# Two gated feed-forward layers with layer norm and low-rank terms

A Trainium2 kernel in raw Bass, and a series of changes to it. Each change is traced through the code, then its result is given.

The kernel takes 2048 tokens in four blocks of 512 and runs two gated feed-forward layers, each followed by a normalisation. The main weights arrive by DMA, ACT copies them to a float32r high part, Pool subtracts to get the low part, and PE sums three products (high by high, high by low, low by high) in PSUM. The first layer streams its weights through a five-slot ring and stores its normalised result in `x1`. The second layer works in two halves of two blocks: in each of eleven trips the two `pair` calls use `banks[0]` to `banks[3]` and `banks[4]` to `banks[7]`, DVE folds the gated products, `down_2` multiplies them by `w2h` and `w2l`, and `take_out` adds the residual. Each engine runs its own instruction stream, and only counting semaphores (`then_inc` against `wait_ge`) order one stream against another.

## The inputs

The reference program's inputs, by name, type and shape:

~~~text
L0_attn_x: float32 [2, 1024, 1024]
L0_attn_w_gate: float32 [2752, 1024]
L0_attn_w_up: float32 [2752, 1024]
L0_attn_w_down: float32 [1024, 2752]
L0_ffn_w1q: float32 [2752, 256]
L0_ffn_a1: float32 [2, 1024]
L0_ffn_b1: float32 [2752, 2]
L0_ffn_w3q: float32 [2752, 256]
L0_ffn_a3: float32 [2, 1024]
L0_ffn_b3: float32 [2752, 2]
L0_ffn_w2q: float32 [1024, 688]
L0_ffn_a2: float32 [2, 2752]
L0_ffn_b2: float32 [1024, 2]
~~~

## The kernel

This version passes the check below. Parts that the changes do not touch are left out, as marked.

~~~python
from contextlib import ExitStack
import concourse.bass as bass
from concourse import mybir
F32 = mybir.dt.float32
F32R = mybir.dt.float32r
I8 = mybir.dt.int8
I32 = mybir.dt.int32
ALU = mybir.AluOpType
ACT = mybir.ActivationFunctionType
AX = mybir.AxisListType
P = 128
TOK, H, I = 2048, 1024, 2752
TB = 512
NB = TOK // TB
NT = TB // P
KH = H // P
CW = 512
NJ = -(-I // CW)
LAST_W = I - (NJ - 1) * CW
EW = 344
KEEP_FROM = I // 2
NC = -(-I // P)
LAST_ROWS = (I - (NC - 2) * P) // 2
RING = 5
SETS = [list(range(4 * j, min(4 * j + 4, NC))) for j in range(NJ)]
ROUNDS = 6
BIG = 1.0e30
EPS = 1e-5
NP = 2 * NC
assert NP == (NJ - 1) * KH + KH // 2
Y_ROWS = NT * H // TB
YC = NC - Y_ROWS
D_ORDER = list(range(NC - 3, YC - 1, -1)) + [NC - 1, NC - 2] + list(range(YC - 1, -1, -1))
Q4 = 4
HQ = H // Q4
KQ = HQ // P
IQ = I // Q4
CQ = -(-IQ // P)
LASTQ = IQ - (CQ - 1) * P
HALF = P // 2
PAIR = HALF + LASTQ
R = 2
LORA = 0.5
STEPS = (CQ - 1) * Q4 + Q4 // 2
IB = (CQ - 1) * Q4 * P + Q4 // 2 * PAIR
LR = 96
NW2 = 2 * CQ
UP = 32
QUAD = (0, UP, 2 * UP, 3 * UP)
LX = QUAD[-1] + 3 * R
PAIRS = STEPS // 2
FOLDS = 2 * CQ
def rows_in(c):
    return P if c < NC - 2 else LAST_ROWS
def first_in(c):
    return c * P if c < NC - 1 else I - LAST_ROWS
def width(j):
    return CW if j < NJ - 1 else LAST_W
def pieces_in(j):
    return KH if j < NJ - 1 else KH // 2
def parts(j, i):
    return (i,) if j < NJ - 1 else (2 * i, 2 * i + 1)
def piece_cols(n):
    return CW if n < KH * (NJ - 1) else 2 * LAST_W
def gate_at(b):
    return 0 if b == 0 else 2 * NP + 3 * NP * (b - 1)
def up_at(b):
    return NP if b == 0 else gate_at(b) + 2 * NP
def down_at(b):
    return gate_at(b + 1) + (NP if b < NB - 1 else 0)
LAST_D = down_at(NB - 1)
USED2 = LAST_D + NP
def rows_of(c):
    return P if c < CQ - 1 else PAIR
def steps_of(c):
    return Q4 if c < CQ - 1 else Q4 // 2
def number(h, p, bb):
    return 2 * PAIRS * h + 2 * p + bb
def ends(p):
    return p % 2 == 1 or p == PAIRS - 1
def place(m):
    c = m // Q4
    return c, m - Q4 * c, rows_of(c)
class Steps:
    def __init__(self, eng, sem):
        self.eng, self.sem, self.base, self.n, self.outer = eng, sem, 0, 0, []
    def mark(self, ins):
        ins.then_inc(self.sem, 1)
        self.n += 1
        return self
    def done(self):
        self.eng.wait_ge(self.sem, self.base + self.n)
    def done_apart(self, passed):
        self.done()
        self.eng.sem_inc(passed, 1)
    def loop(self, i, per):
        self.outer.append((self.base, self.n))
        self.base, self.n = self.base + self.n + i * per, 0
    def end(self, per, count):
        assert self.n == per, (self.n, per)
        base, n = self.outer.pop()
        self.base, self.n = base, n + per * count
def program(nc, xT, xtok, wg, wu, wd, w13, w2, a13, a2, b1, b3, b2, out):
    x1 = nc.dram_tensor("x1", (NB, P, NT, H), F32, kind="Internal").ap()
    with ExitStack() as ctx:
        def sem(name):
            return ctx.enter_context(nc.semaphore(name))
        def bank(name):
            return ctx.enter_context(nc.psum_tensor(name, [P, 512], F32))
        room = 212600
        arena = ctx.enter_context(nc.sbuf_tensor("arena", [P, room], I8))
        start = nc.sbuf_base - room if nc.sbuf_base >= room else 0
        at = {"next": start}
        def sb(name, shape, dt, size, offset=None):
            n = size
            for d in shape[1:]:
                n *= d
            o = at["next"] if offset is None else offset
            if offset is None:
                at["next"] = -(-(o + n) // 32) * 32
                assert at["next"] <= start + room, (name, at["next"] - start)
            at[name] = o
            return nc.alloc_sbuf_tensor_at(name, shape, dt, offset=o)
# ... lines 124 to 165 left out
        def put(name, shape, dt):
            n = 4
            for d in shape[1:]:
                n *= d
            o = over["at"]
            over["at"] = -(-(o + n) // 32) * 32
            return sb(name, shape, dt, 4, offset=o)
        w2h = put("w2h", [P, CQ, H], F32R)
        b13 = put("b13", [P, IB], F32R)
        b2s = put("b2s", [P, H], F32R)
# ... lines 176 to 180 left out
        over["at"] = at["xTh"]
        w2l = put("w2l", [P, CQ, H], F32R)
        w2_in_place = sb("w2_in_place", [P, CQ, H], F32, 4, offset=at["w2l"])
        xa = put("xa", [P, 2, H], F32)
        assert over["at"] <= at["wh"]
        over["at"] = at["hTh"]
        xsh = put("xsh", [P, 2, KQ, TB], F32R)
        xsl = put("xsl", [P, 2, KQ, TB], F32R)
        lx = put("lx", [P, 2, TB], F32R)
        acc = put("acc", [P, 2, R, TB], F32)
        accl = sb("accl", [P, 2, R, TB], F32R, 4, offset=at["acc"])
        assert over["at"] <= at["y"]
        over["at"] = at["hTl"]
        hq0h = put("hq0h", [P, CQ, TB], F32R)
        hq0l = put("hq0l", [P, CQ, TB], F32R)
        hq1h = put("hq1h", [P, CQ, TB], F32R)
        w13l = put("w13l", [P, 2, 2, 512], F32R)
        assert over["at"] <= at["xTh"]
        over["at"] = at["wh"]
        hq1l = put("hq1l", [P, CQ, TB], F32R)
        w13h = put("w13h", [P, 2, 2, 512], F32R)
        assert over["at"] <= at["sgn"]
        hqh, hql = (hq0h, hq1h), (hq0l, hq1l)
        fold = (sb("fold0", [P, CQ, TB], F32, 4, offset=at["hq0l"]), sb("fold1", [P, CQ, TB], F32, 4, offset=at["hq1l"]))
        w13_in_place = sb("w13_in_place", [P, 2, 2, 512], F32, 4, offset=at["w13l"])
        ya = (sb("ya0", [P, 2, H], F32, 4, offset=at["w13l"]), sb("ya1", [P, 2, H], F32, 4, offset=at["w13h"]))
        over["at"] = at["sgn"]
        x1T = put("x1T", [P, 2, KH, P], F32)
        xf = put("xf", [P, KQ, P], F32)
        assert over["at"] <= at["junkd"]
        over["at"] = at["sgn"]
        sg = put("sg", [P, 2, TB], F32)
        h2 = put("h2", [P, 2, TB], F32)
        over["at"] = at["sgn"]
        braw = put("braw", [P, IB], F32)
        assert over["at"] <= at["ident"]
        over["at"] = at["junkd"]
        acch = put("acch", [P, R, TB], F32R)
        assert over["at"] <= at["ident"]
        over["at"] = at["scr"]
        t2s = put("t2s", [P, TB], F32R)
        rest = put("rest", [P, TB], F32)
        sel = put("sel", [P, R, LR], F32R)
        assert over["at"] <= at["mags"]
        halves = sb("halves", [P, KH // 2, P], F32, 4, offset=at["rest"])
        b2raw = sb("b2raw", [P, H], F32, 4, offset=at["t2s"])
        def down_done(name, h):
            c = (at[name] - at[h]) // (TB * 4)
            assert c <= YC
            return LAST_D + 2 * (NC - c)
        def y_tile(b, t):
            return ya[t // 2][:, t % 2, :] if b % 2 == 0 else y[:, t, :]
        banks = [bank(f"bank{i}") for i in range(8)]
        raw_in = [sem(f"raw_in{i}") for i in range(RING)]
        w13_in = [[sem(f"w13_in{i}{w}") for w in range(2)] for i in range(2)]
        x_raw = [sem(f"x_raw{i}") for i in range(KH)]
        x_hi, x_lo = sem("x_hi"), sem("x_lo")
        w2_raw = [sem(f"w2_raw{i}") for i in range(NW2)]
        w2_hi, w2_lo = sem("w2_hi"), sem("w2_lo")
        hi_done, lo_done, pe_used = sem("hi_done"), sem("lo_done"), sem("pe_used")
        g_done, g_freed = sem("g_done"), sem("g_freed")
        u0_copied, w0_ready = sem("u0_copied"), sem("w0_ready")
        u_done, u_freed = sem("u_done"), sem("u_freed")
        t_done, t_hi, t_lo = sem("t_done"), sem("t_hi"), sem("t_lo")
        d_done, d_evac = sem("d_done"), sem("d_evac")
        probe, signs = sem("probe"), sem("signs")
        flag_ready = sem("flag_ready")
        x_in, ve_ready, rstd_ready, nb_ready, norm_done, x1_out = (
            sem("x_in"), sem("ve_ready"), sem("rstd_ready"), sem("nb_ready"), sem("norm_done"), sem("x1_out"))
        xa_in = [sem(f"xa_in{i}") for i in range(2)]
        small_in, b_zero, b_in, b_ready, split_ready, sel_ready = (
            sem("small_in"), sem("b_zero"), sem("b_in"), sem("b_ready"), sem("split_ready"), sem("sel_ready"))
        l_fold = sem("l_fold")
        w13_hi, w13_lo, w13_used = sem("w13_hi"), sem("w13_lo"), sem("w13_used")
        x1t_done, x1t_ready, t1_done, l_ready = sem("x1t_done"), sem("x1t_ready"), sem("t1_done"), sem("l_ready")
        gg_done, uu_done, s_done, h_done, f_done = (
            sem("gg_done"), sem("uu_done"), sem("s_done"), sem("h_done"), sem("f_done"))
        acc_ready, t2_done, t2_ready = sem("acc_ready"), sem("t2_done"), sem("t2_ready")
        qh_done, ql_done, e_done, e_evac, out_done = (
            sem("qh_done"), sem("ql_done"), sem("e_done"), sem("e_evac"), sem("out_done"))
        y_in = [sem(f"y_in{i}") for i in range(2)]
        passed_dve, passed_pool, passed_pe, passed_sp = (
            sem("passed_dve"), sem("passed_pool"), sem("passed_pe"), sem("passed_sp"))
        exact_s = sem("exact_s")
        consts, dve_s, act_s, pool_s = sem("consts"), sem("dve_s"), sem("act_s"), sem("pool_s")
        block = ctx.enter_context(nc.Block())
        FRONT, BACK = slice(0, NT - 1), slice(NT - 1, NT)
        def ring(n, cols=CW):
            return slice(n % RING * CW, n % RING * CW + cols)
        def in_chunk(j, t):
            o = NT * CW * j + t * width(j)
            return slice(o, o + width(j))
        def cols(j):
            return slice(j * CW, j * CW + width(j))
        @block.sync
        def _(sp):
            def load(n, src, cols, rows=P):
                if n >= RING:
                    sp.wait_ge(pe_used, n - RING + 1)
                sp.sem_inc(passed_sp, 1)
                sp.dma_start(w_in_place[0:rows, ring(n, cols)], src).then_inc(raw_in[n % RING], 16)
            def load_gu(w, base, i):
                load(base + i, w[i, :, 0:piece_cols(i)], piece_cols(i))
# ... lines 284 to 294 left out
            def load_up(b):
                for i in range(NP):
                    load_gu(wu, up_at(b), i)
            def load_d(b, d):
                c, n = D_ORDER[d // 2], d % 2
                load(down_at(b) + d, wd[first_in(c):first_in(c) + rows_in(c), n * 512:(n + 1) * 512], CW, rows_in(c))
            def x_tiles(b):
                sp.wait_ge(pe_used, down_at(b) + 2 * Y_ROWS)
                sp.sem_inc(passed_sp, 1)
                sp.dma_start(y[:, :, :], xtok[b, :, :, :]).then_inc(x_in, 16)
# ... lines 305 to 319 left out
            def load_small():
                sp.wait_ge(t_done, NC * NB)
                sp.dma_start(a13s[:, :, :], a13).then_inc(small_in, 16)
                sp.dma_start(a2raw[:, :, :], a2).then_inc(small_in, 16)
# ... lines 324 to 332 left out
            def load_xa(b, t):
                sp.wait_ge(x1_out, 16 * NT * (b + 1))
                i = NT * b + t
                if i >= 2:
                    sp.sem_inc(passed_sp, 1)
                    sp.wait_ge(x1t_done, i - 1)
                sp.sem_inc(passed_sp, 1)
                sp.dma_start(xa[:, i % 2, :], x1[b, :, t, :]).then_inc(xa_in[i % 2], 16)
            def load_13(h, p):
                n = PAIRS * h + p
                if n >= 2:
                    sp.wait_ge(w13_used, n - 1)
                else:
                    sp.wait_ge(pe_used, LAST_D + 2 * Y_ROWS)
                if h and p < 2:
                    sp.sem_inc(passed_sp, 1)
                    sp.wait_ge(out_done, 16 * NT * (2 * h - 1))
                for w in range(2):
                    sp.sem_inc(passed_sp, 1)
                    sp.dma_start(w13_in_place[:, n % 2, w, :], w13[p, w, :, :]).then_inc(w13_in[n % 2][w], 16)
            def load_y(b):
                if b % 2 == 0:
                    sp.wait_ge(w13_used, PAIRS * (b // 2 + 1))
                    sp.sem_inc(passed_sp, 1)
                    for i in range(2):
                        sp.dma_start(ya[i][:, :, :], x1[b, :, 2 * i:2 * i + 2, :]).then_inc(y_in[0], 16)
                else:
                    if b == 1:
                        sp.wait_ge(x1_out, 16 * NT * NB)
                    else:
                        sp.wait_ge(out_done, 16 * NT * (b - 1))
                    sp.sem_inc(passed_sp, 1)
                    sp.dma_start(y[:, :, :], x1[b, :, :, :]).then_inc(y_in[1], 16)
            for d in range(NP):
                if d == 5:
# ... lines 368 to 398 left out
        def _(pool):
# ... lines 400 to 407 left out
            def less(hi, lo, landed, done):
                nc.gpsimd.tensor_tensor(lo, landed, hi.bitcast(F32), ALU.subtract).then_inc(done, 1)
            def low(n, hi, lo, landed):
                pool.wait_ge(hi_done, n + 1)
                less(hi, lo, landed, lo_done)
            def low_gu(base, i):
                s = ring(base + i, piece_cols(i))
                low(base + i, wh[:, s], wl[:, s], w_in_place[:, s])
            def low_x(b, k):
                pool.wait_ge(x_hi, KH * b + k + 1)
                less(xTh[:, k, :], xTl[:, k, :], x_in_place[:, k, :], x_lo)
            def low_d(b, d):
                n, rows = down_at(b) + d, rows_in(D_ORDER[d // 2])
                s = ring(n)
                low(n, wh[0:rows, s], wl[0:rows, s], w_in_place[0:rows, s])
            def gate_times_up(j, t):
                w = w0[:, in_chunk(j, t)]
                pool.wait_ge(u0_copied, 4 * j + t + 1)
                nc.gpsimd.tensor_tensor(w, w, s0[:, in_chunk(j, t)], ALU.mult).then_inc(w0_ready, 1)
# ... lines 427 to 433 left out
            def inv_std(n, whole=slice(0, NT)):
                pool.wait_ge(ve_ready, n + 1)
                nc.gpsimd.tensor_tensor(rstd[:, whole], ve[:, whole], mhalf[:, whole], ALU.pow).then_inc(rstd_ready, 1)
# ... lines 437 to 457 left out
                    def fill(part, value):
                        nonlocal filled
                        nc.gpsimd.memset(part, value).then_inc(pool_s, 1)
                        filled += 1
                        pool.wait_ge(pool_s, filled)
# ... lines 463 to 480 left out
            def low_13(h, p):
                n = PAIRS * h + p
                for w in range(2):
                    pool.wait_ge(w13_hi, 2 * n + w + 1)
                    less(w13h[:, n % 2, w, :], w13l[:, n % 2, w, :], w13_in_place[:, n % 2, w, :], w13_lo)
            def low_q(h, c, bb):
                rows = rows_of(c)
                pool.wait_ge(qh_done, FOLDS * h + 2 * c + bb + 1)
                nc.gpsimd.tensor_tensor(hql[bb][0:rows, c, :], fold[bb][0:rows, c, :], hqh[bb][0:rows, c, :].bitcast(F32),
                                        ALU.subtract).then_inc(ql_done, 1)
            def pairs(h):
                for p in range(PAIRS):
                    if p < PAIRS - 1:
                        low_13(h, p + 1)
                    if h == 0 and p == 3:
                        inv_std(NB - 1)
                    if p and ends(p - 1):
                        low_q(h, (p - 1) // 2, 1)
                    if ends(p):
                        low_q(h, p // 2, 0)
                low_q(h, CQ - 1, 1)
            low_13(0, 0)
            pairs(0)
            inv_std(NB)
            low_13(1, 0)
            inv_std(NB + 1)
            pairs(1)
            inv_std(NB + 2)
            inv_std(2 * NB - 1, FRONT)
            inv_std(2 * NB, BACK)
        @block.scalar
        def _(act):
            st = Steps(act, act_s)
            def high(landed, count, hi, piece):
                act.wait_ge(landed, count)
                nc.scalar.copy(hi, piece).then_inc(hi_done, 1)
            def high_ring(n, cols, rows=P):
                high(raw_in[n % RING], 16 * (n // RING + 1), wh[0:rows, ring(n, cols)], w_in_place[0:rows, ring(n, cols)])
            def high_gu(base, i):
                high_ring(base + i, piece_cols(i))
            def high_d(b, d):
                high_ring(down_at(b) + d, CW, rows_in(D_ORDER[d // 2]))
            def high_x(b, k):
                act.wait_ge(x_raw[k], 16 * b + 16)
                nc.scalar.copy(xTh[:, k, :], x_in_place[:, k, :]).then_inc(x_hi, 1)
# ... lines 526 to 583 left out
            def norm_tile(t, whole):
                nc.scalar.activation(whole, whole, ACT.Identity, scale=rstd[:, t:t + 1],
                                     bias=nbias[:, t:t + 1]).then_inc(norm_done, 1)
            def send_tile(n, t, whole, dst, sent):
                act.wait_ge(norm_done, NT * n + t + 1)
                act.dma_start(dst, whole).then_inc(sent, 16)
            def norm_x1(b, t):
                norm_tile(t, y[:, t, :])
                send_tile(b, t, y[:, t, :], x1[b, :, t, :], x1_out)
            def norm_out(b, t):
                norm_tile(t, y_tile(b, t))
                send_tile(NB + b, t, y_tile(b, t), out[b, :, t, :], out_done)
# ... lines 596 to 602 left out
            def up_0(i):
                high_gu(NP, i)
                if i % KH == 2 and i >= KH:
                    copy_u(i // KH - 1)
# ... lines 607 to 650 left out
                    turned(NB - 1, NJ - 1, 1)
                if d == 29:
                    act.wait_ge(b_in, 16 * 18)
                    nc.scalar.mul(b13[0:LX, :], braw[0:LX, :], LORA).then_inc(b_ready, 1)
                    nc.scalar.mul(b2s[0:LR, :], b2raw[0:LR, :], LORA).then_inc(b_ready, 1)
                if d >= NP - NW2 - 2 and d < NP - 2:
                    e = d - (NP - NW2 - 2)
                    if e == 0:
                        act.wait_ge(t_done, NC * NB)
                    c, sl, rows = e // 2, slice((e % 2) * 512, (e % 2 + 1) * 512), rows_of(e // 2)
                    act.wait_ge(w2_raw[e], 16)
                    nc.scalar.copy(w2h[0:rows, c, sl], w2_in_place[0:rows, c, sl]).then_inc(w2_hi, 1)
            def high_13(h, p):
                n = PAIRS * h + p
                for w in range(2):
                    act.wait_ge(w13_in[n % 2][w], 16 * (n // 2 + 1))
                    if n == 0 and w == 0:
                        act.wait_ge(pe_used, USED2)
                    nc.scalar.copy(w13h[:, n % 2, w, :], w13_in_place[:, n % 2, w, :]).then_inc(w13_hi, 1)
            def turned_x(i):
                act.wait_ge(x1t_done, i + 1)
                if i >= 2:
                    act.wait_ge(t1_done, i - 1)
                    act.wait_ge(l_fold, i - 1)
                for n in range(2):
                    bank = banks[4 * (i % 2) + 2 * n] if i < 2 * NT else banks[5 + n]
                    nc.scalar.copy(x1T[:, i % 2, 4 * n:4 * n + 4, :].rearrange("p k t -> p (k t)"), bank[:, :])\
                        .then_inc(x1t_ready, 1)
            def high_q(h, c, bb):
                rows = rows_of(c)
                act.wait_ge(f_done, FOLDS * h + 2 * c + bb + 1)
                nc.scalar.copy(hqh[bb][0:rows, c, :], fold[bb][0:rows, c, :]).then_inc(qh_done, 1)
            def pairs(h):
                for p in range(PAIRS):
                    if p < PAIRS - 1:
                        high_13(h, p + 1)
                    rows = rows_of(p // 2)
                    for bb in range(2):
                        s = number(h, p, bb)
                        if p == bb == 0:
                            act.wait_ge(l_fold, 2 * NT * (h + 1))
                        for i in range(2):
                            act.wait_ge(gg_done, 2 * s + i + 1)
                            if s:
                                act.wait_ge(h_done, 2 * s + i - 1)
                            nc.scalar.activation(sg[0:rows, i, :], banks[4 * (s % 2) + 2 * i][0:rows, :], ACT.Silu)\
                                .then_inc(s_done, 1)
                        if bb == 1 and ends(p):
                            high_q(h, p // 2, 0)
                        if bb == 0 and p and ends(p - 1):
                            high_q(h, (p - 1) // 2, 1)
                        if p in (4, 5):
                            if p == 4 and bb == 0:
                                act.wait_ge(nb_ready, (NB, NB + 2)[h])
                            t = 2 * (p - 4) + bb
                            if h == 0:
                                norm_x1(NB - 1, t)
                            else:
                                norm_out(1, t)
                high_q(h, CQ - 1, 1)
            def second(b):
                for t in range(NT):
                    if b + 2 < NB:
                        turned_x(NT * (b + 2) + t)
                    if b % 2 and t < 2:
                        if t == 0:
                            act.wait_ge(nb_ready, NB + b)
                        norm_out(b - 1, 2 * t)
                        norm_out(b - 1, 2 * t + 1)
                if b == 1:
                    high_13(1, 0)
            for i in range(2 * NT):
                turned_x(i)
                if i == 1:
                    high_13(0, 0)
            pairs(0)
            second(0)
            second(1)
            pairs(1)
            second(2)
            second(3)
            for n, tiles in ((2 * NB - 1, range(NT - 1)), (2 * NB, (NT - 1,))):
                act.wait_ge(nb_ready, n + 1)
                for t in tiles:
                    norm_out(NB - 1, t)
        @block.vector
        def _(dve):
            st = Steps(dve, dve_s)
            es = Steps(dve, exact_s)
            EXACT = 2 + 31 * (5 + NT) + NT + 1 + NT * (1 + 7 * (I // EW))
            V = nc.vector
# ... lines 742 to 744 left out
            def step(ins):
                st.mark(ins)
# ... lines 747 to 761 left out
            def say_probe():
                st.done()
                V.tensor_scalar(negt[:], tc[:, 0, :], -1.0, None, ALU.mult).then_inc(probe, 1)
            def count(b, r):
                say_probe()
                for t in (0, 1):
                    step(V.tensor_scalar(junkd[:, :], v[:, t, :], tc[:, 0, t:t + 1], None, ALU.is_lt, ALU.add,
                                         accum_out=tc[:, 1, t:t + 1]))
                    st.done()
                dve.wait_ge(signs, ROUNDS * b + r + 1)
                step(V.tensor_tensor(sadd[:], ssum[:, :, 0], ssum[:, :, 1], ALU.add))
                st.done()
                step(V.tensor_scalar(sadd[:], sadd[:], -0.5, I / 2 - 0.25, ALU.mult, ALU.add))
                st.done()
                step(V.tensor_scalar(tc[:, 1, 2:4], sadd[:], 12582912.0, -12582912.0, ALU.add, ALU.add))
                st.done()
            def search(b, meanwhile=None):
# ... lines 779 to 807 left out
                Q = I // 2
# ... lines 809 to 832 left out
                st.done()
                V.tensor_reduce(flag[0:1, 0:1], scr[0:1, 64:96], AX.X, ALU.max).then_inc(flag_ready, 1)
                if meanwhile is not None:
                    meanwhile()
# ... lines 837 to 893 left out
            def take_down(b1):
                dve.wait_ge(x_in, 16 * (b1 + 1))
                for n in range(2):
                    for t in range(NT):
# ... lines 898 to 901 left out
                        s = y[:, t, n * 512:(n + 1) * 512]
                        V.tensor_tensor(s, banks[2 * t + n][:, :], s, ALU.add).then_inc(d_evac, 1)
                dve.wait_ge(d_evac, 8 * (b1 + 1))
            def norm_sums(n, tile, tiles=range(NT), whole=slice(0, NT)):
                for t in tiles:
                    for i in range(2):
                        step(V.bn_stats(stats[:, t, i, :], tile(t)[:, i * 512:(i + 1) * 512]))
                    st.done_apart(passed_dve)
                    step(V.bn_aggr(mv[:, t, :], stats[:, t, :, :].rearrange("p n s -> p (n s)")))
                if tiles[-1] == whole.stop - 1:
                    st.done()
                    if n:
                        dve.wait_ge(norm_done, NT * min(n, 2 * NB - 1))
                        dve.sem_inc(passed_dve, 1)
                    V.tensor_scalar(ve[:, whole], mv[:, whole, 1], EPS, None, ALU.add).then_inc(ve_ready, 1)
            def norm_bias(n, whole=slice(0, NT)):
                dve.wait_ge(rstd_ready, n + 1)
                V.scalar_tensor_tensor(out=nbias[:, whole], in0=mv[:, whole, 0], scalar=-1.0, in1=rstd[:, whole], op0=ALU.mult,
                                       op1=ALU.mult).then_inc(nb_ready, 1)
# ... lines 921 to 979 left out
            dve.wait_ge(split_ready, 1)
            step(V.tensor_scalar(braw[0:LX, :], braw[0:LX, :], split_b[0:LX, 0:1], None, ALU.mult))
            st.done()
            V.scalar_tensor_tensor(out=b13[0:LX, :], in0=b13[0:LX, :].bitcast(F32), scalar=split_b[0:LX, 1:2],
                                   in1=braw[0:LX, :], op0=ALU.mult, op1=ALU.add).then_inc(b_ready, 1)
            V.scalar_tensor_tensor(out=b2s[64:LR, :], in0=b2raw[64:LR, :], scalar=LORA,
                                   in1=b2s[64:LR, :].bitcast(F32), op0=ALU.mult, op1=ALU.subtract).then_inc(b_ready, 1)
            dve.wait_ge(b_ready, 4)
            take_down(NB - 1)
            def fold_x(b, t):
                i = NT * b + t
                dve.wait_ge(x1t_ready, 2 * (i + 1))
                if b >= 2 and t == 0:
                    dve.wait_ge(uu_done, 4 * PAIRS)
                st.done()
                V.tensor_tensor(halves[:], x1T[:, i % 2, 0:KH // 2, :], x1T[:, i % 2, KH // 2:KH, :], ALU.add).then_inc(l_fold, 1)
                dve.wait_ge(l_fold, i + 1)
                step(V.tensor_tensor(xf[:], halves[:, 0:KQ, :], halves[:, KQ:2 * KQ, :], ALU.add))
                st.done()
                tt = slice(t * P, (t + 1) * P)
                step(V.tensor_copy(xsh[:, b % 2, :, tt], xf[:]))
                st.done()
                step(V.tensor_tensor(xsl[:, b % 2, :, tt], xf[:], xsh[:, b % 2, :, tt].bitcast(F32), ALU.subtract))
            def low_rank_x(b):
                dve.wait_ge(t1_done, NT * (b + 1))
                bank, x = banks[(1, 5, 7, 7)[b]], lx[0:LX, b % 2, :]
                st.done()
                step(V.tensor_copy(x, bank[0:LX, :]))
                step(V.tensor_scalar(rest[0:LX, :], bank[0:LX, :], split_x[0:LX, 0:1], None, ALU.mult))
                st.done()
                step(V.scalar_tensor_tensor(out=x, in0=x.bitcast(F32), scalar=split_x[0:LX, 1:2],
                                            in1=rest[0:LX, :], op0=ALU.mult, op1=ALU.add))
                st.done()
                dve.sem_inc(l_ready, 1)
            def pair(h, p, bb):
# ... lines 1015 to 1023 left out
                if p % 2 == 0:
                    ins = V.tensor_tensor(total, h2[0:rows, 0, :], h2[0:rows, 1, :], ALU.add)
                else:
                    step(V.tensor_tensor(total, total, h2[0:rows, 0, :], ALU.add))
                    st.done()
                    ins = V.tensor_tensor(total, total, h2[0:rows, 1, :], ALU.add)
                if ends(p):
                    ins.then_inc(f_done, 1)
                else:
                    step(ins)
                for i in range(2):
                    for r in range(R):
# ... lines 1036 to 1038 left out
                        else:
                            step(V.scalar_tensor_tensor(out=part, in0=h2[0:rows, i, :], scalar=w, in1=part,
                                                        op0=ALU.mult, op1=ALU.add))
                    st.done()
                if ends(p):
                    dve.wait_ge(f_done, FOLDS * h + 2 * c + bb + 1)
            def split_sums(b):
                if b:
                    dve.wait_ge(t2_done, b)
                st.done()
                step(V.tensor_copy(acch[:, :, :], acc[:, b % 2, :, :]))
                st.done()
                V.tensor_tensor(accl[:, b % 2, :, :], acc[:, b % 2, :, :], acch[:, :, :].bitcast(F32), ALU.subtract)\
                    .then_inc(acc_ready, 1)
                dve.wait_ge(acc_ready, b + 1)
            def low_rank_h(b):
                dve.wait_ge(t2_done, b + 1)
                if b:
                    dve.wait_ge(e_done, 2 * NT * b)
                st.done()
                step(V.tensor_copy(t2s[0:LR, :], banks[4][0:LR, :]))
                st.done()
                V.tensor_tensor(t2s[32:64, :], banks[4][32:64, :], t2s[32:64, :].bitcast(F32), ALU.subtract)\
                    .then_inc(t2_ready, 1)
            def take_out(b, t):
                if t == 0:
                    dve.wait_ge(y_in[b % 2], (32, 16)[b % 2] * (b // 2 + 1))
                for n in range(2):
                    dve.wait_ge(e_done, 2 * NT * b + 2 * t + n + 1)
                    s = y_tile(b, t)[:, n * 512:(n + 1) * 512]
                    V.tensor_tensor(s, banks[2 * (t % 2) + n][:, :], s, ALU.add).then_inc(e_evac, 1)
            def pairs(h):
                for p in range(PAIRS):
                    for bb in range(2):
                        pair(h, p, bb)
                        if p == PAIRS - 1 and bb == 0:
                            split_sums(2 * h)
                        s = number(0, p, bb)
                        if h == 0 and 1 <= s <= NT:
                            norm_sums(NB - 1, lambda t: y[:, t, :], [s - 1])
                        if h == 0 and s == 7:
                            norm_bias(NB - 1)
            def second(b):
                low_rank_h(b)
                last = b == NB - 1
                for t in range(NT):
                    if b + 2 < NB:
                        fold_x(b + 2, t)
                    take_out(b, t)
                    if b + 2 < NB and t == NT - 1:
                        low_rank_x(b + 2)
                    dve.wait_ge(e_evac, 2 * NT * b + 2 * (t + 1))
                    n = NB + b + (last and t == NT - 1)
                    norm_sums(n, lambda t: y_tile(b, t), [t], slice(0, NT) if not last else FRONT if t < NT - 1 else BACK)
                    if b % 2 == 0 and t == 1:
                        split_sums(b + 1)
                    if last and t == NT - 2:
                        norm_bias(n, FRONT)
                norm_bias(NB + b + last, BACK if last else slice(0, NT))
            for b in range(2):
                for t in range(NT):
                    fold_x(b, t)
                low_rank_x(b)
            for h in range(2):
                pairs(h)
                second(2 * h)
                second(2 * h + 1)
        @block.tensor
        def _(pe):
            pe.wait_ge(consts, 2)
            def three(dst, ah, al, bh, bl, start, stop):
                nc.tensor.matmul(dst, ah, bh, start=start, stop=False)
                nc.tensor.matmul(dst, ah, bl, start=False, stop=False)
                return nc.tensor.matmul(dst, al, bh, start=False, stop=stop)
            def chunk(b, base, j, done, first_waits, inside=None, takes_x=False):
                for i in range(pieces_in(j)):
# ... lines 1115 to 1128 left out
                    ins.then_inc(pe_used, 1)
                    if inside is not None:
                        inside(i)
            def turn(b, j, p):
                pe.wait_ge(u_freed, 8 + 4 * NJ * b + 4 * (j + 1))
                pe.sem_inc(passed_pe, 1)
                for m, c in enumerate(SETS[j]):
                    rows = rows_in(c)
# ... lines 1137 to 1144 left out
            def turned(b, j):
                pe.wait_ge(t_lo, NC * b + SETS[j][-1] + 1)
                pe.sem_inc(passed_pe, 1)
            def silu_taken(b, n):
                pe.wait_ge(g_freed, 4 * NJ * (b + 1) + n)
                pe.sem_inc(passed_pe, 1)
            def copied(n):
                pe.wait_ge(u0_copied, n)
            def gate(b):
                def inside(i):
                    if i == 3:
                        turn(b - 1, NJ - 1, 1)
# ... lines 1157 to 1162 left out
                def freed(j, t):
                    if j < 2:
                        copied(4 * (NJ - 2 + j) + t + 1)
                    else:
                        pe.wait_ge(g_freed, 4 * NJ + 4 * j + t + 1)
# ... lines 1168 to 1180 left out
            def up_0():
                for j in range(NJ):
                    chunk(0, up_at(0), j, u_done,
                          lambda t: silu_taken(0, 4 * j + t + 1) if j < 2 else copied(4 * (j - 2) + t + 1))
# ... lines 1185 to 1191 left out
                def inside(j, i):
                    if j and i == (3 if j < NJ - 1 else 1):
                        turn(b, j - 1, (j - 1) % 2)
# ... lines 1195 to 1224 left out
            def turn_x(i):
                pe.wait_ge(xa_in[i % 2], 16 * (i // 2 + 1))
                if i < 2:
                    pe.wait_ge(d_evac, 8 * (NB - 1) + 2 * i + 2)
                elif i < 2 * NT:
                    pe.wait_ge(x1t_ready, 2 * (i - 1))
                elif i == 2 * NT:
                    pe.wait_ge(h_done, 4 * PAIRS)
                else:
# ... lines 1234 to 1239 left out
            def low_rank(i):
                b, t = i // NT, i % NT
                bank = banks[(1, 5, 7, 7)[b]]
                pe.wait_ge(x1t_ready, 2 * (i + 1))
                pe.sem_inc(passed_pe, 1)
                if t == 0:
                    if b < 2:
                        pe.wait_ge(d_evac, 8 * (NB - 1) + 5 + 2 * b)
                    else:
                        pe.wait_ge(l_ready, b)
                    pe.sem_inc(passed_pe, 1)
                for k in range(KH):
                    ins = nc.tensor.matmul(bank[0:LX, t * P:(t + 1) * P], a13s[:, k, :], x1T[:, i % 2, k, :],
                                           start=k == 0, stop=k == KH - 1)
                ins.then_inc(t1_done, 1)
            def pair(h, p, bb):
                s, c, rows, n = number(h, p, bb), p // 2, rows_of(p // 2), PAIRS * h + p
                if bb == 0:
                    pe.wait_ge(w13_lo, 2 * n + 2)
                    pe.sem_inc(passed_pe, 1)
                if p == 0:
                    pe.wait_ge(l_ready, 2 * h + bb + 1)
                    pe.sem_inc(passed_pe, 1)
                    if h == 0:
                        pe.wait_ge(d_evac, 8 * NB)
                        pe.wait_ge(x1t_ready, 4 * NT)
                    else:
                        pe.wait_ge(x1t_ready, 8 * NT)
                        if bb:
                            pe.wait_ge(t2_ready, 2)
                    pe.sem_inc(passed_pe, 1)
                xh, xl = xsh[:, bb, :, :], xsl[:, bb, :, :]
                for i in range(2):
                    for w in range(2):
                        dst = banks[4 * (s % 2) + 2 * i + w][0:rows, :]
                        if p:
                            pe.wait_ge((s_done, h_done)[w], 2 * (s - 2) + i + 1)
                            pe.sem_inc(passed_pe, 1)
                        elif h and not bb:
                            pe.wait_ge(e_evac, 4 * NT - 3 + 2 * i + w)
                            pe.sem_inc(passed_pe, 1)
                        for k in range(KQ):
                            mm = slice(k * 256 + i * P, k * 256 + i * P + rows)
                            ins = three(dst, w13h[:, n % 2, w, mm], w13l[:, n % 2, w, mm], xh[:, k, :], xl[:, k, :],
                                        k == 0, False)
                if bb == 1:
                    ins.then_inc(w13_used, 1)
                for i in range(2):
                    mm = slice((2 * p + i) * P, (2 * p + i) * P + rows) if p < PAIRS - 1 else \
                        slice(2 * p * P + i * rows, 2 * p * P + (i + 1) * rows)
                    for w, done in enumerate((gg_done, uu_done)):
                        p0 = QUAD[2 * i + w]
                        nc.tensor.matmul(banks[4 * (s % 2) + 2 * i + w][0:rows, :], b13[p0:p0 + 3 * R, mm],
                                         lx[p0:p0 + 3 * R, bb, :], start=False, stop=True).then_inc(done, 1)
            def low_rank_h(b):
                pe.wait_ge(acc_ready, b + 1)
                pe.sem_inc(passed_pe, 1)
                if b % 2 == 0:
                    pe.wait_ge(s_done, 2 * number(b // 2, PAIRS - 1, 1) + 1)
                else:
                    pe.wait_ge(t2_ready, b)
                pe.sem_inc(passed_pe, 1)
                for r in range(R):
                    nc.tensor.matmul(banks[4][0:LR, :], sel[:, r, :], acch[:, r, :], start=r == 0, stop=False)
                    ins = nc.tensor.matmul(banks[4][0:LR, :], sel[:, r, :], accl[:, b % 2, r, :], start=False, stop=r == R - 1)
                ins.then_inc(t2_done, 1)
            def down_2(b, t):
# ... lines 1307 to 1309 left out
                else:
                    pe.wait_ge(e_evac, 2 * (NT * b + t - 1))
                pe.sem_inc(passed_pe, 1)
                tt = slice(t * P, (t + 1) * P)
                for n in range(2):
                    w = slice(n * 512, (n + 1) * 512)
                    for c in range(CQ):
                        rows = rows_of(c)
                        if t == n == 0 and (c == CQ - 1 or c == 0):
                            pe.wait_ge(ql_done, FOLDS * h + 2 * (CQ - 1) + bb + (c == CQ - 1))
                            pe.sem_inc(passed_pe, 1)
                        three(banks[2 * (t % 2) + n][:, :], hqh[bb][0:rows, c, tt], hql[bb][0:rows, c, tt], w2h[0:rows, c, w],
                              w2l[0:rows, c, w], c == 0, False)
# ... lines 1323 to 1329 left out
                if t == 0:
                    pe.wait_ge(t2_ready, b + 1)
                    pe.sem_inc(passed_pe, 1)
                for n in range(2):
                    nc.tensor.matmul(banks[2 * (t % 2) + n][:, :], t2s[0:LR, tt], b2s[0:LR, n * 512:(n + 1) * 512],
# ... lines 1335 to 1351 left out
def kernel(L0_attn_x, L0_attn_w_gate, L0_attn_w_up, L0_attn_w_down, L0_ffn_w1q, L0_ffn_a1, L0_ffn_b1, L0_ffn_w3q,
# ... lines 1353 to 1357 left out
    def turned(a):
        return np.ascontiguousarray(np.asarray(a).T)
# ... lines 1360 to 1385 left out
    def low_b(b):
        return np.ascontiguousarray(by_step(np.asarray(b)).reshape(CQ * Q4 * P, R)[:IB].T)
# ... lines 1388 to 1406 left out
    aps = [nc.dram_tensor(n, a.shape, F32, kind="ExternalInput").ap() for n, a in arrays.items()]
    o = nc.dram_tensor("out_y", (NB, P, NT, H), F32, kind="ExternalOutput").ap()
# ... lines 1409 to 1412 left out
~~~

## The check

Each version is built for the chip and then run in the instruction-level simulator with its race detector on. The run must end, and the outputs must be finite and agree with the reference within bounds. A version can fail by a data race (a PSUM bank conflict among them), a semaphore race, a deadlock, NaN or inf, wrong values, a read of memory that it has not written, or a refusal by the build. The simulator fills memory that was never written with NaN and refuses most reads of bytes that still belong to an earlier tile.

## Change 1, to the kernel above

This one passes the check and is taken as given; a later change starts from it.

~~~diff
--- before.py
+++ after.py
@@ -494,11 +494,9 @@
                         low_13(h, p + 1)
                     if h == 0 and p == 3:
                         inv_std(NB - 1)
-                    if p and ends(p - 1):
-                        low_q(h, (p - 1) // 2, 1)
-                    if ends(p):
-                        low_q(h, p // 2, 0)
-                low_q(h, CQ - 1, 1)
+                    for bb in range(2):
+                        if ends(p):
+                            low_q(h, p // 2, bb)
             low_13(0, 0)
             pairs(0)
             inv_std(NB)
@@ -1264,9 +1262,8 @@
                         pe.wait_ge(d_evac, 8 * NB)
                         pe.wait_ge(x1t_ready, 4 * NT)
                     else:
+                        pe.wait_ge((e_evac, t2_ready)[bb], (4 * NT, 2)[bb])
                         pe.wait_ge(x1t_ready, 8 * NT)
-                        if bb:
-                            pe.wait_ge(t2_ready, 2)
                     pe.sem_inc(passed_pe, 1)
                 xh, xl = xsh[:, bb, :, :], xsl[:, bb, :, :]
                 for i in range(2):
~~~

## Change 2, on top of change 1

This one passes the check and is taken as given; a later change starts from it.

~~~diff
--- before.py
+++ after.py
@@ -222,7 +222,6 @@
         rest = put("rest", [P, TB], F32)
         sel = put("sel", [P, R, LR], F32R)
         assert over["at"] <= at["mags"]
-        halves = sb("halves", [P, KH // 2, P], F32, 4, offset=at["rest"])
         b2raw = sb("b2raw", [P, H], F32, 4, offset=at["t2s"])
         def down_done(name, h):
             c = (at[name] - at[h]) // (TB * 4)
@@ -990,10 +989,9 @@
                 if b >= 2 and t == 0:
                     dve.wait_ge(uu_done, 4 * PAIRS)
                 st.done()
-                V.tensor_tensor(halves[:], x1T[:, i % 2, 0:KH // 2, :], x1T[:, i % 2, KH // 2:KH, :], ALU.add).then_inc(l_fold, 1)
+                V.tensor_reduce(xf[:], x1T[:, i % 2, :, :].rearrange("p (q h) t -> p h t q", q=Q4), AX.X, ALU.add)\
+                    .then_inc(l_fold, 1)
                 dve.wait_ge(l_fold, i + 1)
-                step(V.tensor_tensor(xf[:], halves[:, 0:KQ, :], halves[:, KQ:2 * KQ, :], ALU.add))
-                st.done()
                 tt = slice(t * P, (t + 1) * P)
                 step(V.tensor_copy(xsh[:, b % 2, :, tt], xf[:]))
                 st.done()
@@ -1077,19 +1075,19 @@
                         if h == 0 and s == 7:
                             norm_bias(NB - 1)
             def second(b):
+                if b % 2:
+                    split_sums(b)
                 low_rank_h(b)
                 last = b == NB - 1
                 for t in range(NT):
                     if b + 2 < NB:
                         fold_x(b + 2, t)
+                        if t == NT - 1:
+                            low_rank_x(b + 2)
                     take_out(b, t)
-                    if b + 2 < NB and t == NT - 1:
-                        low_rank_x(b + 2)
                     dve.wait_ge(e_evac, 2 * NT * b + 2 * (t + 1))
                     n = NB + b + (last and t == NT - 1)
                     norm_sums(n, lambda t: y_tile(b, t), [t], slice(0, NT) if not last else FRONT if t < NT - 1 else BACK)
-                    if b % 2 == 0 and t == 1:
-                        split_sums(b + 1)
                     if last and t == NT - 2:
                         norm_bias(n, FRONT)
                 norm_bias(NB + b + last, BACK if last else slice(0, NT))
~~~

## Change 3, on top of change 2

~~~diff
--- before.py
+++ after.py
@@ -231,7 +231,7 @@
             return ya[t // 2][:, t % 2, :] if b % 2 == 0 else y[:, t, :]
         banks = [bank(f"bank{i}") for i in range(8)]
         raw_in = [sem(f"raw_in{i}") for i in range(RING)]
-        w13_in = [[sem(f"w13_in{i}{w}") for w in range(2)] for i in range(2)]
+        w13_in = [sem(f"w13_in{i}") for i in range(2)]
         x_raw = [sem(f"x_raw{i}") for i in range(KH)]
         x_hi, x_lo = sem("x_hi"), sem("x_lo")
         w2_raw = [sem(f"w2_raw{i}") for i in range(NW2)]
@@ -348,7 +348,7 @@
                     sp.wait_ge(out_done, 16 * NT * (2 * h - 1))
                 for w in range(2):
                     sp.sem_inc(passed_sp, 1)
-                    sp.dma_start(w13_in_place[:, n % 2, w, :], w13[p, w, :, :]).then_inc(w13_in[n % 2][w], 16)
+                    sp.dma_start(w13_in_place[:, n % 2, w, :], w13[p, w, :, :]).then_inc(w13_in[w], 16)
             def load_y(b):
                 if b % 2 == 0:
                     sp.wait_ge(w13_used, PAIRS * (b // 2 + 1))
@@ -660,7 +660,7 @@
             def high_13(h, p):
                 n = PAIRS * h + p
                 for w in range(2):
-                    act.wait_ge(w13_in[n % 2][w], 16 * (n // 2 + 1))
+                    act.wait_ge(w13_in[w], 16 * (n + 1))
                     if n == 0 and w == 0:
                         act.wait_ge(pe_used, USED2)
                     nc.scalar.copy(w13h[:, n % 2, w, :], w13_in_place[:, n % 2, w, :]).then_inc(w13_hi, 1)
@@ -709,13 +709,12 @@
                 for t in range(NT):
                     if b + 2 < NB:
                         turned_x(NT * (b + 2) + t)
-                    if b % 2 and t < 2:
+                    if b == 1 and t == 2:
+                        high_13(1, 0)
+                    if b % 2:
                         if t == 0:
                             act.wait_ge(nb_ready, NB + b)
-                        norm_out(b - 1, 2 * t)
-                        norm_out(b - 1, 2 * t + 1)
-                if b == 1:
-                    high_13(1, 0)
+                        norm_out(b - 1, t)
             for i in range(2 * NT):
                 turned_x(i)
                 if i == 1:
@@ -1270,9 +1269,6 @@
                         if p:
                             pe.wait_ge((s_done, h_done)[w], 2 * (s - 2) + i + 1)
                             pe.sem_inc(passed_pe, 1)
-                        elif h and not bb:
-                            pe.wait_ge(e_evac, 4 * NT - 3 + 2 * i + w)
-                            pe.sem_inc(passed_pe, 1)
                         for k in range(KQ):
                             mm = slice(k * 256 + i * P, k * 256 + i * P + rows)
                             ins = three(dst, w13h[:, n % 2, w, mm], w13l[:, n % 2, w, mm], xh[:, k, :], xl[:, k, :],
~~~

The change keys `w13_in` by weight instead of slot and weight, spreads `norm_out(b - 1, t)` over four tiles with `high_13(1, 0)` before the third, and drops per-bank `e_evac` waits. Two things are to be checked: whether `w13_in[w]` at `16 * (n + 1)` proves load `n` landed, and whether `load_13(1, 0)` gets its `out_done` count while ACT waits in `high_13(1, 0)`.

`load_13(0, 0)` and `load_13(0, 1)` both take the branch that waits for `pe_used` at `LAST_D + 2 * Y_ROWS`; neither waits for ACT to consume the other's data. Their `w = 0` DMAs both increment `w13_in[0]`, to 16 and then 32. The Trainium skill's page "DMA: Bandwidth & Descriptors" states that the 16 arrives as separate increments from engines that finish independently, and that two DMAs in flight on one semaphore can fill each other's count. Eight from each also make 16. ACT's `act.wait_ge(w13_in[w], 16 * (n + 1))` in `high_13(0, 0)` asks for 16, so it can pass while part of `w13_in_place[:, 0, 0, :]` has not landed.

`load_13(1, 0)` waits for `out_done` at 64, four tiles. ACT enters `high_13(1, 0)` at `t == 2` with two tiles sent, 32, and awaits `w13_in[0]` at 192 where eleven loads give 176. `norm_out(0, 2)` and `norm_out(0, 3)` stand behind it, a circle and a second fault. The semaphore fault is met first, because `high_13(0, 0)` follows `turned_x(1)`, ahead of `pairs(0)` and `second(1)`.

Verdict: it fails with a semaphore race.

Result: the version failed with a semaphore race.

~~~text
SemaphoreRace: Activation (I-5375) waits for semaphore $105 w13_in0 >= 16, which can be met by SP (I-1839) (incremented it to 16) and also by SP (I-1844) (incremented it to 32): on hardware the wait may pass after either.
~~~

## Change 4, to the kernel above

~~~diff
--- before.py
+++ after.py
@@ -1264,9 +1264,8 @@
                         pe.wait_ge(d_evac, 8 * NB)
                         pe.wait_ge(x1t_ready, 4 * NT)
                     else:
+                        pe.wait_ge((e_evac, t2_ready)[bb], (4 * NT, 2)[bb])
                         pe.wait_ge(x1t_ready, 8 * NT)
-                        if bb:
-                            pe.wait_ge(t2_ready, 2)
                     pe.sem_inc(passed_pe, 1)
                 xh, xl = xsh[:, bb, :, :], xsl[:, bb, :, :]
                 for i in range(2):
@@ -1274,9 +1273,6 @@
                         dst = banks[4 * (s % 2) + 2 * i + w][0:rows, :]
                         if p:
                             pe.wait_ge((s_done, h_done)[w], 2 * (s - 2) + i + 1)
-                            pe.sem_inc(passed_pe, 1)
-                        elif h and not bb:
-                            pe.wait_ge(e_evac, 4 * NT - 3 + 2 * i + w)
                             pe.sem_inc(passed_pe, 1)
                         for k in range(KQ):
                             mm = slice(k * 256 + i * P, k * 256 + i * P + rows)
~~~

The change replaces the four per-bank `e_evac` waits in PE's `pair(1, 0, 0)` with one wait for `4 * NT` ahead of `x1t_ready`. Two things are to be checked: whether that count covers every `take_out` read of `banks[0]` through `banks[3]` before they are overwritten, and whether DVE can reach that count without anything PE issues after the wait.

`pair(1, 0, 0)` is step 22 and writes `banks[4 * (s % 2) + 2 * i + w]`, which is banks 0 to 3. `take_out` adds two to `e_evac` per tile, after reading `banks[2 * (t % 2) + n]`. In block 1, tile 2 reads banks 0 and 1 at counts 13 and 14, and tile 3 reads banks 2 and 3 at 15 and 16. The Trainium skill's page "PSUM — Partial Sum Buffer" asks for a semaphore guard per bank. One wait for `4 * NT` = 16 before any matmul of the call stands after all four of those reads.

DVE reaches 16 in `take_out(1, 3)`, ahead of `low_rank_x(3)`; the `fold_x(3, 3)` before it already waits for `x1t_ready` at 32. In the kernel above this call also waits for 16, at i = w = 1. Between the new place and that one PE issues only waits and matmuls without `then_inc`, plus `passed_pe`, on which no printed line waits. `gg_done` and `uu_done` come after. To reach 16 DVE therefore needs nothing that PE issues behind the moved wait.

Verdict: it passes the check.

Result: the version passed the check.

## Change 5, to the kernel above

~~~diff
--- before.py
+++ after.py
@@ -992,10 +992,9 @@
                 if b >= 2 and t == 0:
                     dve.wait_ge(uu_done, 4 * PAIRS)
                 st.done()
-                V.tensor_tensor(halves[:], x1T[:, i % 2, 0:KH // 2, :], x1T[:, i % 2, KH // 2:KH, :], ALU.add).then_inc(l_fold, 1)
+                V.tensor_reduce(xf[:], x1T[:, i % 2, :, :].rearrange("p (q h) t -> p h t q", q=Q4), AX.X, ALU.add)\
+                    .then_inc(l_fold, 1)
                 dve.wait_ge(l_fold, i + 1)
-                step(V.tensor_tensor(xf[:], halves[:, 0:KQ, :], halves[:, KQ:2 * KQ, :], ALU.add))
-                st.done()
                 tt = slice(t * P, (t + 1) * P)
                 step(V.tensor_copy(xsh[:, b % 2, :, tt], xf[:]))
                 st.done()
~~~

The change replaces `fold_x`'s two adds through `halves` with one `tensor_reduce` over a rearranged view of `x1T` that writes `xf` and increments `l_fold`. Two things are to be checked: whether the view sums the same four `x1T` slices into each element of `xf`, and whether `l_fold` and `st.done()` order every access to `xf` and ACT's reuse of `x1T`.

`x1T[:, i % 2, :, :]` holds `KH` = 8 slices. With `"p (q h) t -> p h t q"` and q = 4, slice k is 2q + h, so reducing the innermost axis gives `xf[:, h, t]` as the sum of slices h, h + 2, h + 4 and h + 6. The two adds formed `halves[k]` as slices k and k + 4, then added `halves[h]` and `halves[h + 2]`: the same four slices. The output has shape 128 by `KQ` = 2 by 128, that of `xf`, and only the order of the fp32 adds differs.

The earlier readers of `xf` are the `step` instructions that write `xsh` and `xsl` in the preceding fold; the `st.done()` ahead of the reduce waits for both. `braw` shares these bytes before the first fold, and `dve.wait_ge(b_ready, 4)` covers its printed reads. `l_fold` is now raised by the reduce, and `dve.wait_ge(l_fold, i + 1)` stands before the copy that reads `xf`, so the removed `st.done()` has nothing left to order. The reduce is also the only reader of `x1T` in DVE's printed lines. ACT's `turned_x(i)` waits for `l_fold` at i - 1, which means fold i - 2, the last in that slot, has finished reading.

Verdict: it passes the check.

Result: the version passed the check.
